# A change to a kernel

A Trainium2 kernel in Tile. Each change is traced through the code before it is run; then its result is given, and at the end why.

## The inputs

From the reference program:

~~~python
kernel_name = 'mk_adj_preln_d2_adj_256_422be1'
~~~

The reference program's inputs, by name, type and shape:

~~~text
x: float32 [64, 256, 256]
adj: float32 [64, 256, 256]
L0_gnn_W: float32 [256, 256]
L0_gnn_b: float32 [256]
L1_gnn_w_se: float32 [3, 256]
L1_gnn_b_se: float32 [3]
L1_gnn_conv1_w: float32 [256, 256, 1]
L1_gnn_bn1_g: float32 [256]
L1_gnn_bn1_b: float32 [256]
L1_gnn_bn1_m: float32 [256]
L1_gnn_bn1_v: float32 [256]
L1_gnn_conv2_w: float32 [256, 256, 17]
L1_gnn_bn2_g: float32 [256]
L1_gnn_bn2_b: float32 [256]
L1_gnn_bn2_m: float32 [256]
L1_gnn_bn2_v: float32 [256]
L1_gnn_w_msg: float32 [256, 256]
L1_gnn_b_msg: float32 [256]
L1_gnn_w_ih: float32 [768, 512]
L1_gnn_b_ih: float32 [768]
L1_gnn_w_hh: float32 [768, 256]
L1_gnn_b_hh: float32 [768]
~~~

## The kernel

This version passes the check below. Parts that the changes do not touch are left out, as marked.

~~~python
from contextlib import ExitStack
import numpy as np
import concourse.bass as bass
import concourse.tile as tile
from concourse import mybir
from concourse.masks import make_identity
from concourse._compat import with_exitstack
FP = mybir.dt.float32
AF = mybir.ActivationFunctionType
ALU = mybir.AluOpType
AX = mybir.AxisListType
PSUM = bass.MemoryType.PSUM
DRAM = bass.MemoryType.DRAM
EPS = 1e-5
TINY = 1.1754944e-38
W32 = 32
ODD = (1, 5, 9, 13, -15, -11, -7, -3)
TWO = (2, 10, -14, -6)
FOUR = (4, -12)
CPLX = (8,) + FOUR + TWO + ODD
SLOT = {f: 2 + 2 * k for k, f in enumerate(CPLX)}
def turn_of(f):
    return 2.0 * np.pi * f / W32
# ... lines 24 to 38 left out
class Z:
    def __init__(self, t, s, step=1):
        self.both = t[:, s : s + step + 1 : step, :]
        self.re = t[:, s, :]
        self.im = t[:, s + step, :]
def add(e, o, a, b):
    e.tensor_tensor(o, a, b, ALU.add)
def sub(e, o, a, b):
    e.tensor_tensor(o, a, b, ALU.subtract)
R2 = float(np.sqrt(0.5))
class Deferred:
    def __init__(self, tc, engine, tag, steps):
        self.tc, self.engine, self.tag, self.steps = tc, engine, tag, steps
    def __getattr__(self, op):
        def put(*args, **kwargs):
            def go():
                self.tc.keep_in_program_order(getattr(self.engine, op)(*args, **kwargs))
            wide = "2" if len(args[0].shape) > 2 else ""
            self.steps.append((self.tag + wide, go))
        return put
class Pinned:
    def __init__(self, tc, engine):
        self.tc, self.engine = tc, engine
    def __getattr__(self, op):
        def put(*args, **kwargs):
            return self.tc.keep_in_program_order(getattr(self.engine, op)(*args, **kwargs))
        return put
class Paced:
    COST = {"g": (0.3, 0.6), "v": (0.15, 0.35)}
    def __init__(self, g, v):
        self.lines, self.room = ([], []), {"g": 0.0, "v": 0.0}
        self.g0, self.v0, self.v1 = self._end(0, "g", g), self._end(0, "v", v), self._end(1, "v", v)
    def _end(self, n, key, engine):
        paced = self
        class End:
            def __getattr__(self, op):
                def put(*args, **kwargs):
                    wide = int(np.prod(args[0].shape[1:])) // 256
                    one, per = paced.COST[key]
                    paced.put(n, key, one + per * wide, lambda: getattr(engine, op)(*args, **kwargs))
                return put
        return End()
    def put(self, n, key, cost, go):
        self.lines[n].append((key, cost, go))
    def issue(self, v, g):
        for key, us in (("v", v), ("g", g)):
            self.room[key] = min(self.room[key] + us, 1.0)
        for line in self.lines:
            while line:
                key, cost, go = line[0]
                if key == "barrier":
                    if self.lines[0]:
                        break
                elif self.room[key] <= 0.0:
                    break
                else:
                    self.room[key] -= cost
                    go()
                line.pop(0)
    def drain(self):
        for line in self.lines:
            while line:
                key, _, go = line.pop(0)
                if key != "barrier":
                    go()
class Stream:
    COST = {"G": 0.8, "G2": 1.4, "V": 0.5, "V2": 0.9, "A": 0.4, "S": 1.8}
    def __init__(self, steps, ready):
        self.steps, self.ready, self.at = steps, ready, 0
    def done(self):
        return self.at == len(self.steps)
    def issue(self, room):
        last = None
        while not self.done() and self.ready():
            tag, go = self.steps[self.at]
            engine = "G" if tag == "S" else tag[0]
            if room[engine] < self.COST[tag] or {last, engine} == {"V", "G"}:
                return
            room[engine] -= self.COST[tag]
            last = engine
            self.at += 1
            go()
def fft8(v, g, X, A):
    B = list(X)
    steps = []
    def first(m):
        def go():
            add(g, A[m].both, X[m].both, X[m + 4].both)
            sub(g, X[m].both, X[m].both, X[m + 4].both)
        return go
    def left():
        add(g, X[4].both, A[0].both, A[2].both)
        sub(g, A[0].both, A[0].both, A[2].both)
        add(g, X[5].both, A[1].both, A[3].both)
        sub(g, A[1].both, A[1].both, A[3].both)
        add(g, A[2].both, X[4].both, X[5].both)
        sub(g, A[3].both, X[4].both, X[5].both)
        sub(g, X[4].re, A[0].re, A[1].im)
        add(g, X[4].im, A[0].im, A[1].re)
        add(g, X[5].re, A[0].re, A[1].im)
        sub(g, X[5].im, A[0].im, A[1].re)
    def right():
        sub(g, X[6].re, B[1].re, B[1].im)
        add(g, X[6].im, B[1].re, B[1].im)
        add(g, X[7].re, B[3].re, B[3].im)
        sub(g, X[7].im, B[3].re, B[3].im)
        sub(g, A[0].re, B[0].re, B[2].im)
        add(g, A[0].im, B[0].im, B[2].re)
        add(g, A[1].re, B[0].re, B[2].im)
        sub(g, A[1].im, B[0].im, B[2].re)
        sub(g, X[1].re, X[6].re, X[7].re)
        add(g, X[1].im, X[6].im, X[7].im)
        add(g, X[3].re, X[6].re, X[7].re)
        sub(g, X[3].im, X[6].im, X[7].im)
        v.scalar_tensor_tensor(X[0].both, X[1].both, R2, A[0].both, ALU.mult, ALU.add)
        v.scalar_tensor_tensor(X[2].both, X[1].both, -R2, A[0].both, ALU.mult, ALU.add)
        v.scalar_tensor_tensor(X[6].re, X[3].im, -R2, A[1].re, ALU.mult, ALU.add)
        v.scalar_tensor_tensor(X[6].im, X[3].re, R2, A[1].im, ALU.mult, ALU.add)
        v.scalar_tensor_tensor(X[7].re, X[3].im, R2, A[1].re, ALU.mult, ALU.add)
        v.scalar_tensor_tensor(X[7].im, X[3].re, -R2, A[1].im, ALU.mult, ALU.add)
    steps = [first(m) for m in range(4)] + [left, right]
    return steps, (A[2], X[0], X[4], X[6], A[3], X[2], X[5], X[7])
def fft4(g, X, T):
    add(g, T[0].both, X[0].both, X[2].both)
    sub(g, X[0].both, X[0].both, X[2].both)
    add(g, T[1].both, X[1].both, X[3].both)
    sub(g, X[1].both, X[1].both, X[3].both)
    add(g, X[2].both, T[0].both, T[1].both)
    sub(g, X[3].both, T[0].both, T[1].both)
    sub(g, T[0].re, X[0].re, X[1].im)
    add(g, T[0].im, X[0].im, X[1].re)
    add(g, T[1].re, X[0].re, X[1].im)
    sub(g, T[1].im, X[0].im, X[1].re)
    return (X[2], T[0], X[3], T[1])
# ... lines 173 to 182 left out
):
    nc = tc.nc
    B, N, D = x.shape
    P = 128
    KW = conv2_w.shape[2]
    NB = N // P
    DC = D // P
    G = 2
    NR = G * NB
    NG = 8
    WT = N // 16
    GROUPS = B // NG
    assert N == 256 and D == 256 and KW == 17 and B % NG == 0
    dram = ctx.enter_context(tc.tile_pool(name="dram", bufs=1, space=DRAM))
    def scratch(name, shape):
        return dram.tile(shape, FP, tag=name, name=name)
    x2_d = [scratch(f"x2d_{g}", [N, D]) for g in range(B)]
    h2_d = [scratch(f"h2d_{q}", [NG * N, D]) for q in range(GROUPS)]
    hT_d = [scratch(f"hTd_{g}", [P, DC * N]) for g in range(B)]
    xn_d = [scratch(f"xnd_{g}", [P, DC * N]) for g in range(B)]
    h1_d = [scratch(f"h1d_{g}", [P, NB * D]) for g in range(B)]
    wf_d = [scratch(f"wfd_{u}", [P, DC, 3 if u else 2, D]) for u in range(16)]
    const = ctx.enter_context(tc.tile_pool(name="const", bufs=1))
    ident = const.tile([P, P], FP, tag="ident", name="ident")
    make_identity(nc, ident)
    wiT = const.tile([P, 2 * DC, 3 * D], FP, tag="wiT", name="wiT")
    whT = const.tile([P, DC, 3 * D], FP, tag="whT", name="whT")
    bn = const.tile([P, 16], FP, tag="bn", name="bn")
    sc = const.tile([P, 2 * DC], FP, tag="sc", name="sc")
    sh = const.tile([P, 2 * DC], FP, tag="sh", name="sh")
    brzB = const.tile([P, 2 * D], FP, tag="brzB", name="brzB")
    bnB = const.tile([P, 2 * D], FP, tag="bnB", name="bnB")
    dft = const.tile([P, 2, W32, 9], FP, tag="dft", name="dft")
    flip = [0]
    def evict(dst, src):
        flip[0] ^= 1
        if flip[0]:
            nc.vector.tensor_copy(dst, src)
        else:
            nc.scalar.copy(dst, src)
    with ExitStack() as one:
        ps = one.enter_context(tc.tile_pool(name="ps", bufs=8, space=PSUM))
        wts = one.enter_context(tc.tile_pool(name="wts", bufs=1))
        io = one.enter_context(tc.tile_pool(name="io", bufs=2))
        work = one.enter_context(tc.tile_pool(name="work", bufs=2))
        small = one.enter_context(tc.tile_pool(name="small", bufs=3))
        taps = one.enter_context(tc.tile_pool(name="taps", bufs=1))
        def bank(name):
            return ps.tile([P, 512], FP, tag="ps", name=name)
        eye = wts.tile([P, NB, N], FP, tag="eye", name="eye")
# ... lines 233 to 235 left out
        mhalf = wts.tile([P, 2 * NR], FP, tag="mhalf", name="mhalf")
        nc.gpsimd.memset(mhalf, -0.5)
        w0T = wts.tile([P, DC, D], FP, tag="w0T", name="w0T")
        w1T = wts.tile([P, DC, D], FP, tag="w1T", name="w1T")
        wmT = wts.tile([P, DC, D], FP, tag="wmT", name="wmT")
        wsT = wts.tile([P, DC, 96], FP, tag="wsT", name="wsT")
        bse = wts.tile([96, 1], FP, tag="bse", name="bse")
        bse2 = wts.tile([96, 1], FP, tag="bse2", name="bse2")
        b0B = wts.tile([P, D], FP, tag="b0B", name="b0B")
        b1B = wts.tile([P, NB, D], FP, tag="b1B", name="b1B")
        bmB = wts.tile([P, NB, D], FP, tag="bmB", name="bmB")
        w2T = [
            taps.tile([P, KW + 1, D], FP, tag=f"w2T{cc}", name=f"w2T_{cc}") for cc in range(DC)
        ]
        Ls = [wts.tile([96, N], FP, tag=f"L{k}", name=f"L_{k}") for k in range(2)]
        Rs = [wts.tile([96, N], FP, tag=f"R{k}", name=f"R_{k}") for k in range(2)]
# ... lines 252 to 255 left out
        prep = prep_stack.enter_context(tc.tile_pool(name="prep", bufs=1))
        def load_part(src, o0, i, tag):
            nat = prep.tile([P, 2, i], FP, tag=f"nat{i}", name=f"nat_{tag}_{o0}", bufs=2)
            nc.sync.dma_start(
                nat, src[o0 * P : (o0 + 2) * P].rearrange("(c p) i -> p c i", p=P)
            )
            return nat
        def turn_part(dst, nat, o0, i, tag, scale=None):
            if scale is not None:
                for k in range(2):
                    nc.scalar.mul(nat[:, k, :], nat[:, k, :], scale[:, o0 + k : o0 + k + 1])
            for i0 in range(0, i // P, 2):
                t = bank(f"t_{tag}_{i0}_{o0}")
                for q in range(2):
                    for k in range(2):
                        nc.tensor.transpose(
                            t[:, (q * 2 + k) * P : (q * 2 + k + 1) * P],
                            nat[:, k, (i0 + q) * P : (i0 + q + 1) * P],
                            ident,
                        )
                evict(
                    dst[:, i0 : i0 + 2, o0 * P : (o0 + 2) * P],
                    t.rearrange("p (q m) -> p q m", q=2),
                )
        def taps_load(hold, oc):
            w2n = prep.tile([P, D, KW], FP, tag="w2n", name=f"w2n_{oc}")
            nc.gpsimd.dma_start(w2n, conv2_w[oc * P : (oc + 1) * P])
            hold[oc] = w2n
        def taps_scale(hold, oc, part):
            w = hold[oc][:, part * 64 : (part + 1) * 64, :]
            nc.scalar.mul(w, w, sc[:, DC + oc : DC + oc + 1])
# ... lines 287 to 299 left out
        def gate_biases():
            bi = prep.tile([P, 2 * D], FP, tag="bi", name="bi")
            bh = prep.tile([P, 2 * D], FP, tag="bh", name="bh")
            nc.sync.dma_start(bi, b_ih[0 : 2 * D].partition_broadcast(P))
            nc.sync.dma_start(bh, b_hh[0 : 2 * D].partition_broadcast(P))
            nc.vector.tensor_tensor(brzB, bi, bh, ALU.add)
            nc.vector.tensor_tensor(brzB[:, D:], brzB[:, D:], brzB[:, 0:D], ALU.subtract)
            nc.sync.dma_start(bnB[:, 0:D], b_ih[2 * D : 3 * D].partition_broadcast(P))
            nc.sync.dma_start(bnB[:, D:], b_hh[2 * D : 3 * D].partition_broadcast(P))
            nc.sync.dma_start(dft, nc.inline_tensor(dft_table(N, WT), name="dft_c").ap())
        def norms_and_small():
            rows = prep.tile([16, P], FP, tag="rows", name="rows")
            for k, v in enumerate((bn1_g, bn2_g, bn1_b, bn2_b, bn1_m, bn2_m, bn1_v, bn2_v)):
                nc.sync.dma_start(
                    rows[DC * k : DC * (k + 1), :], v.rearrange("(c p) -> c p", p=P)
# ... lines 315 to 318 left out
            ve = prep.tile([P, 4], FP, tag="ve", name="ve")
            nc.vector.tensor_scalar(ve, bn[:, 12:16], EPS, None, ALU.add)
            rs = prep.tile([P, 4], FP, tag="rs", name="rs")
            nc.gpsimd.tensor_tensor(rs, ve, mhalf[:, :4], ALU.pow)
            nc.vector.tensor_tensor(sc, bn[:, 0:4], rs, ALU.mult)
            ms = prep.tile([P, 4], FP, tag="ms", name="ms")
            nc.vector.tensor_tensor(ms, bn[:, 8:12], sc, ALU.mult)
            nc.vector.tensor_tensor(sh, bn[:, 4:8], ms, ALU.subtract)
            ones = prep.tile([P, P], FP, tag="ones", name="ones")
            nc.vector.memset(ones, 1.0)
            dg = prep.tile([P, DC, P], FP, tag="dg", name="dg")
            t = bank("t_b1")
            for c in range(DC):
                nc.vector.tensor_scalar(dg[:, c, :], ident, sh[:, c : c + 1], None, ALU.mult)
                nc.tensor.matmul(
                    t[:, c * P : (c + 1) * P], ones, dg[:, c, :], start=True, stop=True
# ... lines 335 to 337 left out
            wsn = prep.tile([3, D], FP, tag="wsn", name="wsn")
# ... lines 339 to 351 left out
            for g in range(3):
                nc.sync.dma_start(
                    bse[32 * g : 32 * g + 3, :], b_se.rearrange("(p o) -> p o", o=1)
                )
            nc.vector.tensor_scalar(bse2, bse, 2.0, None, ALU.mult)
            for c in range(NB):
                nc.sync.dma_start(bmB[:, c, :], b_msg.partition_broadcast(P))
        hold = {}
        later = []
        for oc in range(DC):
            later += [lambda oc=oc: taps_load(hold, oc)]
            later += [lambda oc=oc, k=k: taps_scale(hold, oc, k) for k in range(D // 64)]
            later += [
                lambda oc=oc, cc=cc, k0=k0: taps_part(hold, oc, cc, k0)
                for cc in range(DC) for k0 in range(0, KW, 4)
            ]
        nat = {}
        def gate_load(tag, src, o0, i):
            nat[tag, o0] = load_part(src, o0, i, tag)
        for tag, src, dst, i in (("wi", w_ih, wiT, 2 * D), ("wh", w_hh, whT, D)):
            loads = [lambda o0=o0, t=(tag, src), i=i: gate_load(*t, o0, i) for o0 in (0, 2, 4)]
            turns = [
                lambda o0=o0, tag=tag, dst=dst, i=i: turn_part(dst, nat[tag, o0], o0, i, tag)
                for o0 in (0, 2, 4)
            ]
            at = 5 if tag == "wi" else len(later) - 2
            later[at:at] = loads[:2]
            later += [turns[0], loads[2]] + turns[1:]
        later += [gate_biases]
        def filter_steps(cc, e, tmp, tmp2):
# ... lines 382 to 387 left out
            def store(steps, f, z):
                def go():
                    u = 1 + CPLX.index(f)
                    s = spec.tile([P, 3, D], FP, tag="st", name=f"st_{cc}_{u}", bufs=2)
                    pin = tc.keep_in_program_order
                    pin(nc.scalar.copy(s[:, 0, :], z.re))
                    pin(nc.gpsimd.tensor_tensor(s[:, 1, :], z.im, z.re, ALU.subtract))
                    pin(nc.gpsimd.tensor_tensor(s[:, 2, :], z.im, z.re, ALU.add))
                    nc.sync.dma_start(wf_d[u][:, cc], s)
                steps.append(("S", go))
            add(g, w[:, 17, :], w[:, 0, :], w[:, 16, :])
            sub(g, w[:, 0, :], w[:, 0, :], w[:, 16, :])
            for k in range(8):
                b = w[:, 17 if k == 0 else k, :]
                add(g, e[:, k, :], b, w[:, k + 8, :])
                sub(g, e[:, k + 8, :], b, w[:, k + 8, :])
            def two_in():
                X = [Z(tmp, 0), Z(tmp, 2), Z(tmp, 4), Z(tmp, 6)]
# ... lines 406 to 419 left out
            def two_out():
                X = [Z(tmp, 0), Z(tmp, 2), Z(tmp, 4), Z(tmp, 6)]
                T = [Z(e, 8), Z(e, 10)]
                for f, z in zip(TWO, fft4(g, X, T)):
                    store(even, f, z)
# ... lines 425 to 439 left out
            def eight():
# ... lines 441 to 446 left out
                def go():
                    s = spec.tile([P, 2, D], FP, tag="st", name=f"st_{cc}_0", bufs=2)
                    pin = tc.keep_in_program_order
                    pin(nc.gpsimd.tensor_tensor(s[:, 0, :], e[:, 0, :], e[:, 1, :], ALU.add))
                    pin(nc.gpsimd.tensor_tensor(s[:, 1, :], e[:, 0, :], e[:, 1, :], ALU.subtract))
                    nc.sync.dma_start(wf_d[0][:, cc], s)
                even.append(("S", go))
            eight()
            v, a = Deferred(tc, nc.vector, "V", odd), Deferred(tc, nc.scalar, "A", odd)
            X = [Z(w, k, 8) for k in range(8)]
            A = [Z(tmp2, 2 * k) for k in range(4)]
            def rotated(z, angle, k):
                c, s = float(np.cos(angle)), float(np.sin(angle))
                a.mul(tmp2[:, k, :], z.im, s)
                a.mul(tmp2[:, k + 1, :], z.im, c)
                v.scalar_tensor_tensor(z.im, z.re, s, tmp2[:, k + 1, :], ALU.mult, ALU.add)
                v.scalar_tensor_tensor(z.re, z.re, c, tmp2[:, k, :], ALU.mult, ALU.subtract)
            for k in range(1, 8):
                rotated(X[k], 2.0 * np.pi * k / 32, 2 * (k % 4))
            inner, where = fft8(v, v, X, A)
            for go in inner:
                go()
            for f, z in zip(ODD, where):
                store(odd, f, z)
            return even, odd
        st = [dict() for _ in range(B)]
        def load(g):
            xt = io.tile([P, NR, D], FP, tag="x", name=f"x_{g}", bufs=4)
            nc.sync.dma_start(xt, x[g : g + G].rearrange("b (c p) d -> p (b c) d", p=P))
            at = io.tile([P, NR, N], FP, tag="adj", name=f"adj_{g}", bufs=3)
            nc.sync.dma_start(at, adj[g : g + G].rearrange("b (c p) d -> p (b c) d", p=P))
            st[g].update(both=(xt, at))
            for b in range(G):
                rb = slice(b * NB, (b + 1) * NB)
                st[g + b].update(xt=xt[:, rb, :], at=at[:, rb, :])
        pin = tc.keep_in_program_order
        def row_moments(g):
            xt, _ = st[g]["both"]
            mv = small.tile([P, NR, 2], FP, tag="mv0", name=f"mv0_{g}", bufs=1)
            for r in range(NR):
                s6 = small.tile([P, 6], FP, tag="st", name=f"st0_{g}_{r}")
                pin(nc.vector.bn_stats(s6, xt[:, r, :]))
                pin(nc.vector.bn_aggr(mv[:, r, :], s6))
            st[g].update(mv=mv)
        def degrees(g):
            _, at = st[g]["both"]
            mv = st[g]["mv"]
            deg = small.tile([P, NR], FP, tag="deg", name=f"deg_{g}", bufs=1)
            pin(nc.vector.tensor_reduce(deg, at, AX.X, ALU.add))
            base = small.tile([P, 2 * NR], FP, tag="base", name=f"base_{g}", bufs=1)
            pin(nc.vector.tensor_scalar(base[:, :NR], deg, 1.0, TINY, ALU.add, ALU.max))
            pin(nc.vector.tensor_scalar(base[:, NR:], mv[:, :, 1], EPS, None, ALU.add))
            pn = small.tile([P, 2 * NR], FP, tag="pn", name=f"pn_{g}", bufs=1)
            pin(nc.vector.tensor_scalar(pn[:, :NR], deg, 1.0, 0.0, ALU.add, ALU.is_gt))
            pin(nc.vector.tensor_scalar(pn[:, NR:], mv[:, :, 0], -1.0, None, ALU.mult))
            st[g].update(base=base, pn=pn)
        def factors(g):
            base, pn = st[g]["base"], st[g]["pn"]
            pw = small.tile([P, 2 * NR], FP, tag="pw", name=f"pw_{g}")
            pin(nc.gpsimd.tensor_tensor(pw, base, mhalf, ALU.pow))
            dis = small.tile([P, NR], FP, tag="dis", name=f"dis_{g}")
            pin(nc.gpsimd.tensor_tensor(dis, pw[:, :NR], pn[:, :NR], ALU.mult))
            rsd = small.tile([P, NR], FP, tag="rsd", name=f"rsd_{g}")
            pin(nc.gpsimd.tensor_tensor(rsd, pw[:, NR:], dis, ALU.mult))
            nmr = small.tile([P, NR], FP, tag="nmr", name=f"nmr_{g}")
            pin(nc.gpsimd.tensor_tensor(nmr, pn[:, NR:], rsd, ALU.mult))
            st[g].update(rsd=rsd, nmr0=nmr, dis0=dis)
        def layer0_in(g):
            xt, _ = st[g]["both"]
            rsd, nmr, dis = st[g]["rsd"], st[g]["nmr0"], st[g]["dis0"]
            hs = work.tile([P, NR, D], FP, tag="hs", name=f"hs_{g}")
            for r in range(NR):
                pin(nc.scalar.activation(
                    hs[:, r, :], xt[:, r, :], AF.Relu,
                    bias=nmr[:, r : r + 1], scale=rsd[:, r : r + 1],
                ))
            for b in range(G):
                rb = slice(b * NB, (b + 1) * NB)
                st[g + b].update(hs=hs[:, rb, :], dis=dis[:, rb])
        def turn_adj(g):
            s = st[g]
            t = bank(f"at_{g}").rearrange("p (c i) -> p c i", c=NB)
            for jc in range(NB):
                for ic in range(NB):
                    nc.tensor.transpose(
                        t[:, jc, ic * P : (ic + 1) * P], s["at"][:, ic, jc * P : (jc + 1) * P], ident
                    )
            s["adjT"] = work.tile([P, NB, N], FP, tag="adjT", name=f"adjT_{g}", bufs=5)
            nc.scalar.copy(s["adjT"], t)
            s["adjH"] = work.tile([P, NB, N], FP, tag="adjH", name=f"adjH_{g}")
            nc.gpsimd.tensor_tensor(s["adjH"], s["adjT"], eye, ALU.add)
        def aggregate(g):
            s = st[g]
            t = bank(f"ag_{g}").rearrange("p (c i) -> p c i", c=DC)
            for fc in range(DC):
                for jc in range(NB):
                    nc.tensor.matmul(
                        t[:, fc, :], s["hs"][:, jc, fc * P : (fc + 1) * P], s["adjH"][:, jc, :],
                        start=(jc == 0), stop=(jc == NB - 1),
                    )
            s["aggT"] = work.tile([P, DC, N], FP, tag="aggT", name=f"aggT_{g}")
            nc.scalar.copy(s["aggT"], t)
        def project(g):
# ... lines 550 to 557 left out
            x2 = work.tile([P, NB, D], FP, tag="x2", name=f"x2_{g}")
            mv = small.tile([P, NB, 2], FP, tag="mv1", name=f"mv1_{g}")
            for ib in range(NB):
                pre = small.tile([P, D], FP, tag="pre", name=f"pre_{g}_{ib}", bufs=2)
# ... lines 562 to 567 left out
                s6 = small.tile([P, 6], FP, tag="st", name=f"st1_{g}_{ib}")
# ... lines 569 to 571 left out
            rs = small.tile([P, NB], FP, tag="rs", name=f"rs_{g}")
            ve = small.tile([P, NB], FP, tag="ve", name=f"ve_{g}")
            nc.vector.tensor_scalar(ve, mv[:, :, 1], EPS, None, ALU.add)
            nm = small.tile([P, NB], FP, tag="nm", name=f"nm_{g}")
            nc.vector.tensor_scalar(nm, mv[:, :, 0], -1.0, None, ALU.mult)
            nc.gpsimd.tensor_tensor(rs, ve, mhalf[:, :NB], ALU.pow)
            nmr = small.tile([P, NB], FP, tag="nmr1", name=f"nmr1_{g}")
            nc.gpsimd.tensor_tensor(nmr, nm, rs, ALU.mult)
            s.update(x2=x2, nmr=nmr, rs=rs)
        def norm(g):
            s = st[g]
            x2, nmr, rs = s["x2"], s["nmr"], s["rs"]
            h2 = work.tile([P, NB, D], FP, tag="h2", name=f"h2_{g}", bufs=3)
# ... lines 585 to 594 left out
        def turn_h(g):
# ... lines 596 to 604 left out
            s["hT"] = work.tile([P, DC, N], FP, tag="h2T", name=f"h2T_{g}")
            nc.vector.tensor_copy(s["hT"], t)
            nc.sync.dma_start(hT_d[g].rearrange("p (c n) -> p c n", c=DC), s["hT"])
        def embed(g):
# ... lines 609 to 615 left out
            L, R = Ls[g % 2], Rs[g % 2]
            nc.vector.tensor_scalar(R[0:32, :], t[0:32, :N], bse[0:32, :], None, ALU.add)
            nc.vector.tensor_scalar(
                L[0:32, :], t[0:32, :N], 2.0, bse2[0:32, :], ALU.mult, ALU.add
# ... lines 620 to 622 left out
        def to_rows(g, wT, bias, tag, bufs):
# ... lines 624 to 631 left out
            o = work.tile([P, NB, D], FP, tag=tag, name=f"{tag}o_{g}", bufs=bufs)
# ... lines 633 to 635 left out
        def conv1(g):
            h1 = to_rows(g, w1T, b1B, "c1", 2)
            nc.sync.dma_start(h1_d[g].rearrange("p (c d) -> p c d", c=NB), h1)
        def messages(g):
            st[g]["msg"] = to_rows(g, wmT, bmB, "ms", 2)
        def distance(g):
            s = st[g]
            L, R = Ls[g % 2], Rs[g % 2]
            t = bank(f"di_{g}").rearrange("p (c i) -> p c i", c=NB)
            for mc in range(NB):
                nc.tensor.matmul(
                    t[:, mc, :], L[:, mc * P : (mc + 1) * P], R, start=True, stop=True
                )
            e = work.tile([P, NB, N], FP, tag="e", name=f"e_{g}")
            nc.scalar.activation(e, t, AF.Exp)
            s["aT"] = work.tile([P, NB, N], FP, tag="aT", name=f"aT_{g}")
            nc.gpsimd.tensor_tensor(s["aT"], e, s["adjT"], ALU.mult)
        def pass_messages(g):
# ... lines 654 to 661 left out
            xn = work.tile([P, DC, N], FP, tag="xnT", name=f"xnT_{g}")
# ... lines 663 to 676 left out
        for n in range(B + 3):
            if n % G == 0 and n + 2 * G < B:
                load(n + 2 * G)
            if 2 <= n <= B + 1:
# ... lines 681 to 683 left out
            if n + 1 < B:
                turn_adj(n + 1)
            if n % G == 1 and n + 3 < B:
                row_moments(n + 3)
            if n % G == 0 and n + G < B:
                degrees(n + G)
                factors(n + G)
            room = {"G": 5.0, "V": 2.2, "A": 1.6}
            for stream in streams:
                stream.issue(room)
            if n >= 3:
                pass_messages(n - 3)
            if 2 <= n <= B + 1:
                embed(n - 2)
            if n % G == 1 and n + 1 < B:
                layer0_in(n + 1)
            if n < B:
# ... lines 701 to 714 left out
            if n >= 2 and later:
                for go in later[:3]:
                    go()
                later = later[3:]
                if not later:
                    prep_stack.close()
                    spec = one.enter_context(tc.tile_pool(name="spec", bufs=1))
                    e = spec.tile([P, 16, D], FP, tag="e", name="fe")
                    tmp = spec.tile([P, 8, D], FP, tag="tmp", name="ftmp")
                    tmp2 = spec.tile([P, 8, D], FP, tag="tmp2", name="ftmp2")
                    (e0, o0), (e1, o1) = (filter_steps(cc, e, tmp, tmp2) for cc in range(DC))
                    folds = 18
                    even0 = Stream(e0, lambda: True)
                    odd0 = Stream(o0, lambda: even0.at >= folds)
                    even1 = Stream(e1, even0.done)
                    odd1 = Stream(o1, lambda: even1.at >= folds and odd0.done())
                    streams = [even0, odd0, even1, odd1]
        assert streams and all(stream.done() for stream in streams)
    ps_m = ctx.enter_context(tc.tile_pool(name="ps_m", bufs=3, space=PSUM))
    ps_gate = ctx.enter_context(tc.tile_pool(name="ps_gate", bufs=2, space=PSUM))
    stream = ctx.enter_context(tc.tile_pool(name="stream", bufs=3))
    big = ctx.enter_context(tc.tile_pool(name="big", bufs=1))
    io2 = ctx.enter_context(tc.tile_pool(name="io2", bufs=2))
    sm2 = ctx.enter_context(tc.tile_pool(name="sm2", bufs=2))
    pe, act, vec, pool = (
        Pinned(tc, e) for e in (nc.tensor, nc.scalar, nc.vector, nc.gpsimd)
    )
    due = []
    share = [1.0, 1.0]
    paced = Paced(pool, vec)
    def after(beats, go):
        due.append([beats, go])
    def beat(us, v=0.0, g=0.0):
        now = []
        for d in list(due):
            d[0] -= 1
            if d[0] < 0:
                now.append(d[1])
                due.remove(d)
        for go in now:
            go()
        paced.issue(share[0] * us - v, share[1] * us - g)
    H1 = 4
    h1s = {}
    def h1_load(q, g):
        h1 = io2.tile([P, NB, D], FP, tag="h1l", name=f"h1l_{q}_{g}", bufs=H1)
        nc.sync.dma_start(h1, h1_d[q * NG + g].rearrange("p (c d) -> p c d", c=NB))
        h1s[q, g] = h1
    def spectra(q):
        Xf = big.tile([P, W32, DC, NG * WT], FP, tag="Xf", name=f"Xf_{q}")
        def keep(g, cb, t):
            act.copy(Xf[:, :, cb, g * WT : (g + 1) * WT], t)
        for g in range(NG):
            h1 = h1s.pop((q, g))
            for cb in range(DC):
                t = ps_m.tile([P, W32, WT], FP, tag="m", name=f"df_{q}_{g}_{cb}")
                for nb in range(NB):
                    pe.matmul(
                        t[:, :, 7 * nb : 7 * nb + 9],
                        h1[:, nb, cb * P : (cb + 1) * P],
                        dft[:, nb],
                        start=(nb == 0), stop=(nb == NB - 1), skip_group_check=True,
                    )
                beat(0.97)
                keep(g, cb, t)
            if g + H1 < NG:
                h1_load(q, g + H1)
        return Xf
    def sums(q, u, Xf):
        f = SLOT[CPLX[u - 1]]
        xs = stream.tile([P, DC, P], FP, tag="xs", name=f"xs_{q}_{u}", bufs=4)
        add(pool, xs, Xf[:, f], Xf[:, f + 1])
        return xs
    def product(q, u, Xf, xs, U):
        wf = stream.tile([P, DC, 3 if u else 2, D], FP, tag="wf", name=f"wf_{q}_{u}")
        nc.sync.dma_start(wf, wf_d[u])
        o = (
            Xf.rearrange("p s c w -> p s (c w)")[:, 2 * u : 2 * u + 2, :] if u < 8
            else U[:, 2 * u - 16 : 2 * u - 14, :]
        )
        def real(dst, src, k):
            for cb in range(DC):
                pe.matmul(
                    dst, src[:, cb, :], wf[:, cb, k, :], start=(cb == 0), stop=(cb == DC - 1)
                )
        t = ps_m.tile([P, 2, D], FP, tag="m", name=f"y_{q}_{u}")
        if u == 0:
            for s in range(2):
                real(t[:, s, :], Xf[:, s], s)
            after(1, lambda: act.copy(o, t))
            beat(1.7)
            return
        f = SLOT[CPLX[u - 1]]
        real(t[:, 0, :], Xf[:, f + 1], 2)
        real(t[:, 1, :], Xf[:, f], 1)
        k32 = sm2.tile([P, 2, D], FP, tag="k32", name=f"k32_{q}_{u}")
        after(1, lambda: act.copy(k32, t))
        beat(1.7)
        t1 = ps_m.tile([P, 2 * D], FP, tag="m", name=f"y1_{q}_{u}")
        real(t1[:, 0:D], xs, 0)
        def out_parts():
            sub(vec, o[:, 0, :], t1[:, 0:D], k32[:, 0, :])
            add(vec, o[:, 1, :], t1[:, 0:D], k32[:, 1, :])
        after(1, out_parts)
        beat(0.9)
    def inverse_even(q, Ue, y):
        v, g = paced.v0, paced.g0
        S = lambda k: Ue[:, k, :]
        H = fft4(g, [Z(Ue, 8), Z(Ue, 10), Z(Ue, 12), Z(Ue, 14)], [Z(y, 0), Z(y, 2)])
        add(g, y[:, 4, :], S(0), S(1))
        sub(g, y[:, 5, :], S(0), S(1))
        Y8 = Z(Ue, 2)
        add(g, y[:, 8, :], y[:, 4, :], Y8.re)
        sub(g, y[:, 10, :], y[:, 4, :], Y8.re)
        sub(g, y[:, 9, :], y[:, 5, :], Y8.im)
        add(g, y[:, 11, :], y[:, 5, :], Y8.im)
        K0, K1 = Z(Ue, 0), Z(Ue, 2)
        add(g, K0.both, Z(Ue, 4).both, Z(Ue, 6).both)
        sub(g, K1.both, Z(Ue, 4).both, Z(Ue, 6).both)
        sub(g, S(4), K1.re, K1.im)
        add(g, S(5), K1.re, K1.im)
        e8 = [None] * 8
        for k, val, s in ((0, K0.re, 1.0), (1, S(4), R2), (2, K0.im, -1.0), (3, S(5), -R2)):
            v.scalar_tensor_tensor(y[:, 12 + k, :], val, -s, y[:, 8 + k, :], ALU.mult, ALU.add)
            v.scalar_tensor_tensor(y[:, 8 + k, :], val, s, y[:, 8 + k, :], ALU.mult, ALU.add)
            e8[k], e8[k + 4] = y[:, 8 + k, :], y[:, 12 + k, :]
        tw = {}
        for i in (1, 3, 2):
            a = 2.0 * np.pi * i / 16
            c, s = float(np.cos(a)), float(np.sin(a))
            k = {1: 4, 3: 6, 2: 0}[i]
            v.scalar_tensor_tensor(S(k), H[i].re, c / s, H[i].im, ALU.mult, ALU.subtract)
            v.scalar_tensor_tensor(S(k + 1), H[i].im, c / s, H[i].re, ALU.mult, ALU.add)
            tw[i] = (S(k), s)
            tw[i + 4] = (S(k + 1), -s)
        tw[0] = (H[0].re, 1.0)
        tw[4] = (H[0].im, -1.0)
        for i in range(8):
            val, s = tw[i]
            v.scalar_tensor_tensor(y[:, i, :], val, s, e8[i], ALU.mult, ALU.add)
            v.scalar_tensor_tensor(y[:, i + 8, :], val, -s, e8[i], ALU.mult, ALU.add)
    def inverse_odd(q, where, spare, y, i0):
        v = paced.v1
        if i0 == 0:
            paced.put(1, "barrier", 0.0, None)
        for i, z in list(enumerate(where))[i0 : i0 + 4]:
            if i == 0:
                add(v, y[:, 0, :], y[:, 0, :], z.re)
                sub(v, y[:, 8, :], y[:, 8, :], z.im)
                continue
            a = 2.0 * np.pi * i / 32
            c, s = float(np.cos(a)), float(np.sin(a))
            t = spare[i % 2].both
            v.scalar_tensor_tensor(t[:, 0, :], z.re, c / s, z.im, ALU.mult, ALU.subtract)
            v.scalar_tensor_tensor(t[:, 1, :], z.im, c / s, z.re, ALU.mult, ALU.add)
            v.scalar_tensor_tensor(y[:, i, :], t[:, 0, :], s, y[:, i, :], ALU.mult, ALU.add)
            v.scalar_tensor_tensor(
                y[:, i + 8, :], t[:, 1, :], -s, y[:, i + 8, :], ALU.mult, ALU.add
            )
    def residual(q, y):
        src = h2_d[q].rearrange("(p i) d -> p i d", i=16)
        hold = {}
        def fetch(i0):
            if i0 < 16:
                hr = io2.tile([P, 4, D], FP, tag="hr", name=f"hr_{q}_{i0}", bufs=2)
                nc.sync.dma_start(hr, src[:, i0 : i0 + 4, :])
                hold[i0] = hr
        def go(i0):
            def run():
                add(pool, y[:, i0 : i0 + 4, :], y[:, i0 : i0 + 4, :], hold.pop(i0))
                fetch(i0 + 8)
            return run
        fetch(0)
        fetch(4)
        for i0 in range(0, 16, 4):
            paced.put(0, "g", 3.0, go(i0))
    def finish_conv(q, y):
        xcT = big.tile([P, DC, NG * WT, 16], FP, tag="xcT", name=f"xcT_{q}")
        for i0 in (0, 8, 4, 12):
            for oc in range(DC):
                t = ps_m.tile([P, 4, P], FP, tag="m", name=f"yt_{q}_{i0}_{oc}")
                for i in range(4):
                    pe.transpose(
                        t[:, i, :], y[:, i0 + i, oc * P : (oc + 1) * P], ident
                    )
                beat(0.4)
                act.activation(
                    xcT[:, oc, :, i0 : i0 + 4], t.rearrange("p i g -> p g i"), AF.Relu,
                    bias=sh[:, DC + oc : DC + oc + 1],
                )
        return xcT
    RC, ZC = slice(0, D), slice(D, 2 * D)
    W1 = [whT[:, 0], whT[:, 1], wiT[:, DC]]
    W2 = [wiT[:, 0], wiT[:, 1], wiT[:, DC + 1]]
    T1, T2, T3, T4 = (
        big.tile([P, 3, D], FP, tag=f"T{k}", name=f"T{k}") for k in range(1, 5)
    )
    def gate_weights():
        g = paced.g0
        for k in range(3):
            sub(g, T1[:, k], W1[k][:, ZC], W1[k][:, RC])
            sub(g, T2[:, k], W2[k][:, ZC], T1[:, k])
            sub(g, T3[:, k], W2[k][:, ZC], W1[k][:, ZC])
            sub(g, T4[:, k], W2[k][:, RC], T2[:, k])
    def gate_inputs(q, g):
        n = q * NG + g
        ld = {"n": n, "q": q, "g": g}
        ld["hx"] = hx = io2.tile([P, 2 * DC, N], FP, tag="hx", name=f"hx_{n}")
        nc.sync.dma_start(hx[:, 0:DC], hT_d[n].rearrange("p (c n) -> p c n", c=DC))
        nc.sync.dma_start(hx[:, DC:], xn_d[n].rearrange("p (c n) -> p c n", c=DC))
        return ld
    def gate_rows(ld):
        n, q, g = ld["n"], ld["q"], ld["g"]
        ld["h2"] = h2 = io2.tile([P, NB, D], FP, tag="h2l", name=f"h2l_{n}")
        nc.sync.dma_start(
            h2, h2_d[q][g * N : (g + 1) * N].rearrange("(c p) d -> p c d", p=P)
        )
        ld["x2"] = x2 = io2.tile([P, NB, D], FP, tag="x2l", name=f"x2l_{n}")
        nc.sync.dma_start(x2, x2_d[n].rearrange("(c p) d -> p c d", p=P))
    def gate_parts(ld, xcT):
        n, hx = ld["n"], ld["hx"]
        base = ld["g"] * N
        xc = xcT.rearrange("p c t i -> p c (t i)")
        tok = [slice(i * P, (i + 1) * P) for i in range(NB)]
        ctok = [slice(base + i * P, base + (i + 1) * P) for i in range(NB)]
        S1, S2, S3, S4 = (
            sm2.tile([P, 3, P], FP, tag=f"S{k}", name=f"S{k}_{n}", bufs=1 + (k < 3))
            for k in range(1, 5)
        )
        ld.update(
            A1=[[hx[:, k, t] for k in range(3)] for t in tok],
            A2=[
                [xc[:, c, t] for c in range(DC)] + [hx[:, DC + 1, tok[i]]]
                for i, t in enumerate(ctok)
            ],
            S1=S1, S2=S2, S3=S3, S4=S4,
        )
        def s12():
            add(vec, S1[:, 0:DC], hx[:, 0:DC, tok[1]], xc[:, :, ctok[1]])
            add(vec, S1[:, DC], hx[:, DC, tok[1]], hx[:, DC + 1, tok[1]])
            sub(vec, S2, S1, hx[:, 0:3, tok[0]])
        def s34():
            sub(pool, S4[:, 0:DC], xc[:, :, ctok[0]], S2[:, 0:DC])
            sub(pool, S4[:, DC], hx[:, DC + 1, tok[0]], S2[:, DC])
            sub(pool, S3, hx[:, 0:3, tok[0]], hx[:, 0:3, tok[1]])
        return s12, s34
    def three(dst, A, W, start):
        for k in range(3):
            pe.matmul(
                dst, A[k], W[k], start=(start and k == 0), stop=(k == 2), skip_group_check=True
            )
    def parts(S):
        return [S[:, k] for k in range(3)]
    def copied(ld, src, tag):
        ld[tag] = t = sm2.tile([P, D], FP, tag=tag, name=f"{tag}_{ld['n']}", bufs=1)
        act.copy(t, src)
    banks = {}
    def bank_of(tag):
        k = banks.get(tag, 0)
        banks[tag] = k + 1
        t = ps_gate.tile([P, 2 * D], FP, tag=tag, name=f"{tag}_{k}", bufs=1 + (tag == "n"))
        if tag == "n":
            act.copy(t, bnB)
        elif tag == "ta":
            act.copy(t[:, RC], brzB[:, RC])
        else:
            act.copy(t[:, ZC], brzB[:, ZC])
        return t
    ready = {}
    def gates_n(ld, nb):
        pn = ready.pop(("n", nb))
        for off, pairs in (
            (D, list(zip(ld["A1"][nb][:DC], (whT[:, c] for c in range(DC))))),
            (0, [(ld["A1"][nb][DC], wiT[:, DC])]
             + list(zip(ld["A2"][nb], (wiT[:, 0], wiT[:, 1], wiT[:, DC + 1])))),
        ):
            for k, (a, w) in enumerate(pairs):
                pe.matmul(
                    pn[:, off : off + D], a, w[:, 2 * D :],
                    start=False, stop=(k == len(pairs) - 1), skip_group_check=True,
                )
        ld[f"pn{nb}"] = pn
    def gates_out(ld, nb):
        n, h2, x2, pn, rz = ld["n"], ld["h2"], ld["x2"], ld[f"pn{nb}"], ld["rz"][nb]
        uu = sm2.tile([P, D], FP, tag="u", name=f"u_{n}_{nb}")
        nn = sm2.tile([P, D], FP, tag="nn", name=f"nn_{n}_{nb}")
        df, ot = h2[:, nb, :], x2[:, nb, :]
        def inner():
            vec.scalar_tensor_tensor(uu, rz[:, RC], 1.0, pn[:, D:], ALU.add, ALU.mult)
            vec.scalar_tensor_tensor(uu, uu, 0.5, pn[:, 0:D], ALU.mult, ALU.add)
        def outer():
            act.activation(nn, uu, AF.Tanh)
            ready["n", nb] = bank_of("n")
        def plain():
            pool.tensor_tensor(df, df, nn, ALU.subtract)
            pool.tensor_tensor(ot, ot, nn, ALU.add)
        def scaled():
            vec.scalar_tensor_tensor(df, rz[:, ZC], 1.0, df, ALU.add, ALU.mult)
            vec.scalar_tensor_tensor(ot, df, 0.5, ot, ALU.mult, ALU.add)
            if nb == NB - 1:
                nc.sync.dma_start(out[n].rearrange("(c p) d -> p c d", p=P), x2)
        after(2, inner)
        after(3, outer)
        after(4, plain)
        after(6, scaled)
    def gates(ld, between, nxt):
        n = ld["n"]
        ta, tc_ = ready.pop("ta"), ready.pop("tc")
        tb = ps_gate.tile([P, 2 * D], FP, tag="tb", name=f"tb_{n}", bufs=1)
        rz = [
            sm2.tile([P, 2 * D], FP, tag=f"rz{k}", name=f"rz_{n}_{k}", bufs=1) for k in range(NB)
        ]
        ld["rz"] = rz
        three(ta[:, RC], ld["A1"][0], [w[:, RC] for w in W1], False)
        after(1, lambda: copied(ld, ta[:, RC], "p1"))
        beat(1.3)
        three(tb[:, RC], ld["A2"][0], [w[:, RC] for w in W2], True)
        after(2, lambda: add(vec, rz[0][:, RC], ld["p1"], tb[:, RC]))
        beat(1.3)
        three(tb[:, ZC], ld["A2"][1], parts(T4), True)
        beat(1.3)
        three(tc_[:, ZC], parts(ld["S1"]), parts(T1), False)
        after(1, lambda: copied(ld, tc_[:, ZC], "p5"))
        beat(1.3)
        between[0]()
        three(ta[:, RC], parts(ld["S2"]), parts(T2), False)
        after(1, lambda: copied(ld, ta[:, RC], "u2"))
        beat(1.3)
        three(tc_[:, ZC], parts(ld["S4"]), [w[:, ZC] for w in W2], False)
        def first_rows():
            act.activation(rz[0], rz[0], AF.Tanh, scale=0.5)
            ready["tc"] = bank_of("tc")
        after(1, lambda: add(vec, rz[0][:, ZC], ld["u2"], tc_[:, ZC]))
        after(2, first_rows)
        beat(1.3)
        gate_rows(ld)
        gates_n(ld, 0)
        gates_out(ld, 0)
        beat(2.6, v=0.2)
        three(ta[:, RC], parts(ld["S3"]), parts(T3), False)
        def second_rows():
            copied(ld, ta[:, RC], "u3")
            ready["ta"] = bank_of("ta")
            add(vec, rz[1][:, RC], ld["u3"], tb[:, ZC])
            add(pool, rz[1][:, ZC], ld["u3"], ld["p5"])
        after(1, second_rows)
        after(3, lambda: act.activation(rz[1], rz[1], AF.Tanh, scale=0.5))
        beat(1.3, v=0.4)
        between[1]()
        gates_n(ld, 1)
        gates_out(ld, 1)
        if nxt is not None:
            after(0, nxt[0])
            after(1, nxt[1])
        beat(2.6, v=0.8, g=0.7)
    LEAD = 4
    AHEAD = 3
    order = list(range(8)) + [8 + m for m in (0, 4, 1, 5, 2, 6, 3, 7)]
    for tag, bufs in (("ta", 1), ("tc", 1), ("n", 2)):
        for k in range(bufs):
            t = ps_gate.tile([P, 2 * D], FP, tag=tag, name=f"first_{tag}_{k}", bufs=bufs)
            pe.matmul(t, ident, brzB, start=True, stop=True)
    ready["ta"], ready["tc"] = bank_of("ta"), bank_of("tc")
    for nb in range(NB):
        ready["n", nb] = bank_of("n")
    for g in range(H1):
        h1_load(0, g)
    Xf = spectra(0)
    xs = {u: sums(0, u, Xf) for u in range(1, AHEAD)}
    gate_weights()
    prev, ld, nxt = None, None, None
    def step(q, k):
        if q == GROUPS or k >= 16:
            return
        if k + AHEAD < 16:
            xs[order[k + AHEAD]] = sums(q, order[k + AHEAD], Xf)
        product(q, order[k], Xf, xs.pop(order[k], None), U)
        if k == 7:
            after(1, lambda: inverse_even(q, Xf.rearrange("p s c w -> p s (c w)"), y))
        if k > 8 and k % 2:
            after(1, steps[(k - 9) // 2])
        if k == 9:
            after(1, lambda: residual(q, y))
        if prev is None:
            share[:] = 0.65, 0.6
        else:
            share[:] = (0.9, 0.5) if k == 15 else (0.6, 0.45)
        if k==15: print("k15",[len(l) for l in paced.lines])
        if k == 15:
            for go in tail:
                after(1, go)
    for q in range(GROUPS + 1):
        if q < GROUPS:
            U = big.tile([P, 24, D], FP, tag="U", name=f"U_{q}")
            y = big.tile([P, 16, D], FP, tag="yy", name=f"yy_{q}")
            Xs = [Z(U, 2 * m) for m in range(8)]
            As = [Z(U, 16 + 2 * m) for m in range(4)]
            steps, where = fft8(paced.v1, paced.v1, Xs, As)
            tail = [
                steps[4], steps[5],
                lambda q=q, w=where, t=(Xs[1], Xs[3]), y=y: inverse_odd(q, w, t, y, 0),
                lambda q=q, w=where, t=(Xs[1], Xs[3]), y=y: inverse_odd(q, w, t, y, 4),
            ]
        if prev is not None:
            ld = gate_inputs(q - 1, 0)
            for k, go in enumerate(gate_parts(ld, prev)):
                after(2 + k, go)
        for k in range(LEAD):
            step(q, k)
        for g in range(NG):
            k = LEAD + 2 * g
            if prev is None:
                step(q, k)
                step(q, k + 1)
            else:
                ahead, nxt = None, None
                if g + 1 < NG:
                    ahead = gate_inputs(q - 1, g + 1)
                    nxt = gate_parts(ahead, prev)
                gates(ld, (lambda: step(q, k), lambda: step(q, k + 1)), nxt)
                ld = ahead
            if q + 1 < GROUPS and g >= NG - H1:
                h1_load(q + 1, g - NG + H1)
        if q < GROUPS:
            if q + 1 < GROUPS:
                share[:] = 1.0, 0.8
                Xf = spectra(q + 1)
                xs = {u: sums(q + 1, u, Xf) for u in range(1, AHEAD)}
            while due:
                beat(0.0)
            print("LINE",q,[len(l) for l in paced.lines]); paced.drain()
            prev = finish_conv(q, y)
    while due:
        beat(0.0)
_INS = [
    "x", "adj", "L0_gnn_W", "L0_gnn_b",
    "L1_gnn_w_se", "L1_gnn_b_se",
    "L1_gnn_conv1_w", "L1_gnn_bn1_g", "L1_gnn_bn1_b", "L1_gnn_bn1_m", "L1_gnn_bn1_v",
    "L1_gnn_conv2_w", "L1_gnn_bn2_g", "L1_gnn_bn2_b", "L1_gnn_bn2_m", "L1_gnn_bn2_v",
    "L1_gnn_w_msg", "L1_gnn_b_msg", "L1_gnn_w_ih", "L1_gnn_b_ih", "L1_gnn_w_hh", "L1_gnn_b_hh",
]
_OUTS = [((64, 256, 256), "float32")]
def kernel(**inputs):
    import numpy as _np
    import concourse.bacc as _bacc
    import concourse.tile as _tile
    from concourse import mybir as _mybir
    from concourse.bass_utils import run_bass_kernel_spmd as _run
    nc = _bacc.Bacc("TRN2", target_bir_lowering=False, num_devices=1)
    arrays, args = {}, []
    for name in _INS:
        a = _np.ascontiguousarray(inputs[name])
        arrays[f"in_{name}_dram"] = a
        args.append(nc.dram_tensor(f"in_{name}_dram", a.shape, _mybir.dt.from_np(a.dtype), kind="ExternalInput").ap())
    for i, (shape, dtype) in enumerate(_OUTS):
        dt = _mybir.dt.from_np(_np.dtype(dtype))
        args.append(nc.dram_tensor(f"out_{i}_dram", shape, dt, kind="ExternalOutput").ap())
# ... lines 1172 to 1176 left out
~~~

## The check

Each version is built for the chip and then run in the instruction-level simulator with its race detector on. The run must end, and the outputs must be finite and agree with the reference within bounds. A version can fail by a data race, a semaphore race, a deadlock, NaN or inf, wrong values, a read of memory that it has not written, or a refusal by the build. The simulator fills memory that was never written with NaN and refuses most reads of bytes that still belong to an earlier tile. Tile gives a tile its slot at its first write; tiles of one tag take their slots in the order in which the code first writes them, while other ready work may be reordered; a deadlock over slots is found when the kernel is built.

## Change 1, to the kernel above

~~~diff
--- before.py
+++ after.py
@@ -66,7 +66,7 @@
 class Paced:
     COST = {"g": (0.3, 0.6), "v": (0.15, 0.35)}
     def __init__(self, g, v):
-        self.lines, self.room = ([], []), {"g": 0.0, "v": 0.0}
+        self.lines, self.room = ([], [], []), {"g": 0.0, "v": 0.0}
         self.g0, self.v0, self.v1 = self._end(0, "g", g), self._end(0, "v", v), self._end(1, "v", v)
     def _end(self, n, key, engine):
         paced = self
@@ -87,7 +87,7 @@
             while line:
                 key, cost, go = line[0]
                 if key == "barrier":
-                    if self.lines[0]:
+                    if self.lines[0] or self.lines[2]:
                         break
                 elif self.room[key] <= 0.0:
                     break
@@ -95,8 +95,9 @@
                     self.room[key] -= cost
                     go()
                 line.pop(0)
-    def drain(self):
-        for line in self.lines:
+    def drain(self, which=(0, 2, 1)):
+        for n in which:
+            line = self.lines[n]
             while line:
                 key, _, go = line.pop(0)
                 if key != "barrier":
@@ -887,7 +888,7 @@
         fetch(0)
         fetch(4)
         for i0 in range(0, 16, 4):
-            paced.put(0, "g", 3.0, go(i0))
+            paced.put(2, "g", 3.0, go(i0))
     def finish_conv(q, y):
         xcT = big.tile([P, DC, NG * WT, 16], FP, tag="xcT", name=f"xcT_{q}")
         for i0 in (0, 8, 4, 12):
@@ -1060,7 +1061,8 @@
         after(1, second_rows)
         after(3, lambda: act.activation(rz[1], rz[1], AF.Tanh, scale=0.5))
         beat(1.3, v=0.4)
-        between[1]()
+        for go in between[1:]:
+            go()
         gates_n(ld, 1)
         gates_out(ld, 1)
         if nxt is not None:
@@ -1081,69 +1083,78 @@
         h1_load(0, g)
     Xf = spectra(0)
     xs = {u: sums(0, u, Xf) for u in range(1, AHEAD)}
-    gate_weights()
     prev, ld, nxt = None, None, None
     def step(q, k):
         if q == GROUPS or k >= 16:
             return
         if k + AHEAD < 16:
             xs[order[k + AHEAD]] = sums(q, order[k + AHEAD], Xf)
-        product(q, order[k], Xf, xs.pop(order[k], None), U)
-        if k == 7:
-            after(1, lambda: inverse_even(q, Xf.rearrange("p s c w -> p s (c w)"), y))
-        if k > 8 and k % 2:
-            after(1, steps[(k - 9) // 2])
-        if k == 9:
-            after(1, lambda: residual(q, y))
+        product(q, order[k], Xf, xs.pop(order[k], None), inv.get("U"))
         if prev is None:
-            share[:] = 0.65, 0.6
+            share[:] = 0.75, 0.7 if k < 12 else 1.0
         else:
             share[:] = (0.9, 0.5) if k == 15 else (0.6, 0.45)
+        if k == 7:
+            after(1, lambda: inverse_even(q, Xf.rearrange("p s c w -> p s (c w)"), inv["y"]))
+        if k > 8 and k % 2:
+            after(1, inv["steps"][(k - 9) // 2])
+        if k == 9:
+            after(1, lambda: residual(q, inv["y"]))
         if k==15: print("k15",[len(l) for l in paced.lines])
         if k == 15:
-            for go in tail:
+            for go in inv["tail"]:
                 after(1, go)
+    inv = {}
+    def inverse_of(q):
+        U = big.tile([P, 24, D], FP, tag="U", name=f"U_{q}")
+        y = big.tile([P, 16, D], FP, tag="yy", name=f"yy_{q}")
+        Xs = [Z(U, 2 * m) for m in range(8)]
+        As = [Z(U, 16 + 2 * m) for m in range(4)]
+        steps, where = fft8(paced.v1, paced.v1, Xs, As)
+        spare = (Xs[1], Xs[3])
+        inv.update(
+            U=U, y=y, steps=steps,
+            tail=[
+                steps[4], steps[5],
+                lambda: inverse_odd(q, where, spare, y, 0),
+                lambda: inverse_odd(q, where, spare, y, 4),
+            ],
+        )
     for q in range(GROUPS + 1):
-        if q < GROUPS:
-            U = big.tile([P, 24, D], FP, tag="U", name=f"U_{q}")
-            y = big.tile([P, 16, D], FP, tag="yy", name=f"yy_{q}")
-            Xs = [Z(U, 2 * m) for m in range(8)]
-            As = [Z(U, 16 + 2 * m) for m in range(4)]
-            steps, where = fft8(paced.v1, paced.v1, Xs, As)
-            tail = [
-                steps[4], steps[5],
-                lambda q=q, w=where, t=(Xs[1], Xs[3]), y=y: inverse_odd(q, w, t, y, 0),
-                lambda q=q, w=where, t=(Xs[1], Xs[3]), y=y: inverse_odd(q, w, t, y, 4),
-            ]
-        if prev is not None:
-            ld = gate_inputs(q - 1, 0)
-            for k, go in enumerate(gate_parts(ld, prev)):
-                after(2 + k, go)
         for k in range(LEAD):
             step(q, k)
+        if q > 0:
+            while due:
+                beat(0.0)
+            print("LINE at end of",q-1,[len(l) for l in paced.lines]); paced.drain()
+            prev = finish_conv(q - 1, inv["y"])
+            ld = gate_inputs(q - 1, 0)
+            for go in gate_parts(ld, prev):
+                go()
+        if q < GROUPS:
+            inverse_of(q)
+        per = 3 if q == GROUPS - 1 else 2
         for g in range(NG):
-            k = LEAD + 2 * g
+            todo = [lambda k=LEAD + per * g + i: step(q, k) for i in range(per)]
             if prev is None:
-                step(q, k)
-                step(q, k + 1)
+                for go in todo:
+                    go()
             else:
                 ahead, nxt = None, None
                 if g + 1 < NG:
                     ahead = gate_inputs(q - 1, g + 1)
                     nxt = gate_parts(ahead, prev)
-                gates(ld, (lambda: step(q, k), lambda: step(q, k + 1)), nxt)
+                gates(ld, todo, nxt)
                 ld = ahead
             if q + 1 < GROUPS and g >= NG - H1:
                 h1_load(q + 1, g - NG + H1)
-        if q < GROUPS:
-            if q + 1 < GROUPS:
-                share[:] = 1.0, 0.8
-                Xf = spectra(q + 1)
-                xs = {u: sums(q + 1, u, Xf) for u in range(1, AHEAD)}
-            while due:
-                beat(0.0)
-            print("LINE",q,[len(l) for l in paced.lines]); paced.drain()
-            prev = finish_conv(q, y)
+        if q == 0:
+            gate_weights()
+        if q + 1 < GROUPS:
+            print("LINE before spectra",q,[len(l) for l in paced.lines]); paced.drain((0,))
+            share[:] = 1.0, 1.0
+            Xf = spectra(q + 1)
+            xs = {u: sums(q + 1, u, Xf) for u in range(1, AHEAD)}
     while due:
         beat(0.0)
 _INS = [
~~~

### Trace

1. The diff, in order.
 - `Paced.lines` grows from two lists to three; the barrier tests lines 0 and 2.
 - `drain(which=(0, 2, 1))` takes a list of lines.
 - `residual` puts its four adds on line 2 instead of line 0; they touch `y`, `hr`.
 - `gates` runs `between[1:]`.
 - The early `gate_weights()` goes (T1 to T4); `step` uses `inv` for `U`, `y`, `steps`, `tail`, and `share` is set earlier, with new values.
 - `inverse_of(q)` makes `U`, `yy`, the fft8 steps and the tail.
 - The group loop runs LEAD products, then flushes `due`, drains, runs `finish_conv(q - 1)`, then `inverse_of(q)`; `per` is 3 for q=7, else 2.
 - `gate_weights` moves to the end of q=0; before `spectra(q + 1)` only line 0 is drained.

2. Names. GROUPS = 64/8 = 8. For k=0..3, `product` gets `inv.get("U")`, which is None at q=0 and the old U later. `order[k]` is below 8 there, so `o` is taken from `Xf` and U is never indexed. `inv["y"]` is first read in the lambda from k=7, after `inverse_of(q)`. `finish_conv(q - 1, inv["y"])` runs before `inverse_of(q)` replaces it. No name is read unset.

3. Step counts. With per=2, g=0 gives k=4,5; g=5 gives 14,15; g=6,7 give 16 to 19, which return at `k >= 16`. With per=3 (q=7), g=3 gives 13,14,15 and later ones return. `todo` binds k by default argument, so each of 4..15 runs once. At q=8 `step` returns and the gates of group 7 run.

4. Xf has one slot. Does `spectra(q + 1)` overwrite an Xf still awaited? Its readers in the lines are those of `inverse_even`, all on line 0, and `paced.drain((0,))` issues them first. Line 1 works on U and y. Products read Xf before k=15 ends. Closed.

5. `gate_weights` at q=0 queues 12 subtractions on line 0, and the drain directly after issues them. Outside `gate_weights`, T1 to T4 are first read in `gates` at q=1. The operands are SBUF fp32 on the Pool engine. Closed.

6. `U`, `yy`, `xcT`: before `inverse_of(q)`, `due` is emptied, lines 0, 2, 1 are drained and `finish_conv` has read y. xcT of group q-2 was last read by gates of the previous trip. No old reader is left behind a new first write.

7. Now line 2. The add is `add(pool, y[:, i0 : i0 + 4, :], y[:, i0 : i0 + 4, :], hold.pop(i0))`; it must follow `inverse_even`'s last writes of those rows. Formerly it sat behind them on line 0. Does anything hold line 2 until line 0 is empty? In `issue` only a "barrier" entry looks at other lines. `residual` puts none on line 2; the barrier is put on line 1 by `inverse_odd`. An add goes out as soon as `room["g"]` is positive when line 2 is visited.

8. The contents of line 0 from `inverse_even`: first all "g" entries, then all "v". The g part: fft4 has six double ops at 0.3+0.6*2 = 1.5 and four singles at 0.9, together 12.6; two singles, 1.8; four, 3.6; K0 and K1, 3.0; S(4), S(5), 1.8. The sum is 22.8. The v part: 8 + 6 + 16 = 30 ops at 0.5, which is 15.0. While line 0's head is "g", line 0 takes the g room to zero or below before line 2 is visited, so line 2 waits. Once the head is "v", line 0 stops on v room and g room is free.

9. First trip, q=0. `inverse_even` is queued at the second beat of k=8 (after(1) set after product 7). Then 0.9 + 7*2.6 = 19.1 us of beats pass to the end of k=15, at g shares 0.7 to 1.0. That is about 0.63 + 7.28 + 7.8 = 15.7, plus at most 1.0 at the start and an overrun of one op. 22.8 is not reached, so the head stays "g" and no residual add goes out. The partial drain then empties line 0, and line 2 follows in `spectra(1)`. Group 0 is right in this respect.

10. Middle trip, q=1, per=2. k=7 is the last product of g=1, k=9 that of g=2. One `gates` call has beats 4*1.3 + 1.3 + 1.3 + 2.6 + 1.3 + 2.6 = 14.3 us, plus two products of 2.6, so 19.5 us. At g share 0.45, less 0.7, about 8.1 of g room comes per call. 22.8 is used up after some 2.8 calls, about g=4; the residual entries have been on line 2 since around g=3. The drain of line 0 comes only after g=7, so the paced issue decides.

11. From there the head of line 0 is "v". v room comes at about 0.6*19.5 - 1.4 = 10.3 per call, so 15.0 of v needs about one and a half calls. Each beat of 1.3 us gives 0.78 v, one or two ops, and 0.585 g. After the last g single (0.9) the room is above -0.9, so it is positive again in about two beats. Then line 0 breaks on v, and line 2 issues the first add with 25 or so v ops still waiting. Could both rooms line up so that line 0 empties first? Room is capped at 1.0, and 30 ops at 0.5 cannot go in one call of `issue`.

12. The effect. fft4's T are `[Z(y, 0), Z(y, 2)]`, so H[1] is y rows 0,1 and H[3] rows 2,3. The early add changes rows 0 to 3 before or amid the twiddle ops that read H[1] and H[3]. Later `v.scalar_tensor_tensor(y[:, i, :], val, s, e8[i], ...)` writes y[:, i] without reading its old value, so the residual in those rows is lost. Rows 4 to 7 follow about 3.0 of g room later, likely still early.

13. Is this a race instead? `Pinned` keeps each op in program order and the semaphores follow that order, so accesses are ordered; the program order itself is wrong. The rows read are already written and finite (scratch from fft4 at least), so no NaN comes from the unwritten fill. `hr` is loaded by `fetch` before its add. `Z` views and engines are legal as before.

14. Weighing. Allocation, Xf reuse, `inv` and `gate_weights` close. The certain fault is the residual on line 2 overtaking `inverse_even` on line 0 in groups such as q=1, where the pacing lets the v tail stand for over a gate call. h2 is dropped from, and mixed into, the convolution output, which feeds the gates and the output. The forecast is finite wrong values. Lines of h2's norm are left out, and the verdict does not need them.

Verdict before the run: it gives wrong values (chance of passing: 7 in 100).

### Result

The version read memory that it had not written, or went out of bounds.

~~~text
RuntimeError: Attempt to read data for sbuf tensor yy_1_9101 (id: 1941) accessed memory that's potentially conflicting with
  - yy_0_8566 (line 1110, id: 1874)
~~~

## Trying a fix

Step 11 found the overtaking. In group 1 the residual add for rows 4 to 7 reads rows 6 and 7 of `yy_1`, which only the final loop of `inverse_even` writes, contrary to step 13; their bytes still belong to `yy_0`. Line 2 needs a barrier that tests line 0 alone.

~~~diff
--- before.py
+++ after.py
@@ -88,5 +88,5 @@
                 key, cost, go = line[0]
                 if key == "barrier":
-                    if self.lines[0] or self.lines[2]:
+                    if self.lines[0] or (line is not self.lines[2] and self.lines[2]):
                         break
                 elif self.room[key] <= 0.0:
@@ -888,4 +888,5 @@
         fetch(0)
         fetch(4)
+        paced.put(2, "barrier", 0.0, None)
         for i0 in range(0, 16, 4):
             paced.put(2, "g", 3.0, go(i0))
~~~

`inverse_even` is queued before `residual`, so the barrier holds all four adds until its last write. Excluding line 2 from its own test avoids a self-block, while line 1 still waits for both. A full drain takes line 0 first, so it keeps the order too. The `hr` and `y` tiles are finished before the next group takes them. Remaining risk lies in the moved `finish_conv` and the shifted PSUM and slot order, which trace as sound. Chance of passing: 87 in 100.

The patched version passed the check.

The run passed and the refusal is gone, which bears out the order over lines; the patched version was not run on a chip. The message names no rows: 6 and 7 come from counting. "only the final loop of `inverse_even` writes" is too wide: `inverse_odd` and the adds write them later. The patch cures the fault, giving up any issue of the adds before the end of line 0's v tail. The loop head in `issue` could hold line 2 instead.

## Why change 1 failed

In `issue` only a "barrier" entry looks at another line, so while `issue` paces the lines, the order of a line behind all of line 0 is sure only where one is queued; shared g room holds line 2 only while the head of line 0 is a "g" op. A full drain also takes line 0 first, but it comes too late here. Before the change the adds stood on line 0, behind the writes of `inverse_even`, and needed none.

The code settles the chip: program order itself is wrong, so the second add would read the last group's values in rows 6 and 7, and the later plain writes would drop the residual added there (not run).

The trace in hindsight. Steps 7 to 11 found the overtaking; the slip is in step 13: "The rows read are already written and finite (scratch from fft4 at least)". The `fft4` scratch covers rows 0 to 3 only, yet the claim was carried over to all four adds.

Step 12 had already said that rows 4 to 7 follow early. Listing their writers would have shown `y[:, 4, :]` and `y[:, 5, :]` in the g part, and nothing for 6 and 7 before the last loop, where they are the 27th and 29th of the 30 v ops. The second add needs about 3.0 / 0.45 = 6.7 us of beats after the first; at share 0.6 that gives about 4.0 of v room, or 8 ops of 0.5. With about 5 v ops issued at the first add, that falls far short of the 27th.

Step 13 also looked only at never-written fill, whereas `yy` has one slot in a `bufs=1` pool, used by each group in turn. The check refuses such a read during the run, before outputs are compared. So the refused read came ahead of the wrong values that step 14 forecast.

To carry over. When a change moves an op that reads a tile to another queue than the tile's writers, list the first writer of every row the op reads, not just the first slice, and find what orders the op behind each; for most reads, one unwritten row in a reused slot is refused before any wrong value is compared.
